# A change to a kernel

A Trainium2 kernel in raw Bass. Each change is traced through the code before it is run; then its result is given, and at the end why.

## The inputs

From the reference program:

~~~python
kernel_name = 'mk_adj_preln_d2_adj_512_d3a94c'
~~~

The reference program's inputs, by name, type and shape:

~~~text
x: float32 [128, 128, 512]
adj: bool [128, 128, 128]
L0_gnn_map_w: float32 [512, 512]
L0_gnn_map_b: float32 [512]
L0_gnn_q_w: float32 [512, 512]
L0_gnn_q_b: float32 [512]
L0_gnn_k_w: float32 [512, 512]
L0_gnn_k_b: float32 [512]
L0_gnn_gcn_map_w: float32 [512, 512]
L0_gnn_gcn_map_b: float32 [512]
L0_gnn_gcn_W: float32 [64, 64]
L1_gnn_Wq: float32 [512, 256]
L1_gnn_Wk: float32 [512, 256]
L1_gnn_Wv: float32 [512, 256]
L1_gnn_Wo: float32 [256, 512]
L1_gnn_bo: float32 [512]
~~~

## The kernel

This version passes the check below. Parts that the changes do not touch are left out, as marked.

~~~python
from contextlib import ExitStack
import numpy as np
import concourse.bass as bass
from concourse import mybir
from concourse.alu_op_type import AluOpType as ALU
ACT = mybir.ActivationFunctionType
AX_X = mybir.AxisListType.X
F32 = mybir.dt.float32
F32R = mybir.dt.float32r
BF16 = mybir.dt.bfloat16
I32 = mybir.dt.int32
U8 = mybir.dt.uint8
P = 128
B, D = 128, 512
KT = D // P
QUAD = 4
GROUPS = B // QUAD
DH = 64
H0, H1 = 8, 4
PAIRS0, PAIRS1 = H0 // 2, H1 // 2
INNER = H1 * DH
HB = 4
VW = DH + 2
# ... lines 24 to 26 left out
SCALE = DH ** -0.5
# ... lines 28 to 32 left out
NEWTON = 3
EXCLUDED = 3e38
LN_OPS = 5 + 4 * NEWTON
NORM_OPS = 3 + 4 * NEWTON
BASE = 2
def count(n):
    return BASE + n
# ... lines 40 to 46 left out
    def link(ins, plain=False):
        ins.then_inc(sem, 1)
        done[0] += 1
        assert done[0] <= total
        if done[0] < total:
            if plain:
                wait_apart(pool, sem, first + done[0], passed)
            else:
                pool.wait_ge(sem, first + done[0])
    return link
def rsqrt_steps(nc, link, y, v, vh, a, minus_half, three_halves):
    tt = nc.gpsimd.tensor_tensor
    link(tt(vh, v, minus_half, ALU.mult), plain=True)
    link(nc.gpsimd.tensor_scalar(y.bitcast(I32), v.bitcast(I32), -0.5, RSQRT_SEED, ALU.mult, ALU.add))
    for _ in range(NEWTON):
        link(tt(a, y, y, ALU.mult))
        link(tt(a, a, vh, ALU.mult))
        link(tt(a, a, three_halves, ALU.add))
        link(tt(y, a, y, ALU.mult))
def row_stats(nc, dve, x, st, bn_done, first, passed):
    nc.vector.bn_stats(st[:, 0:6], x).then_inc(bn_done, 1)
    wait_apart(dve, bn_done, first + 1, passed)
# ... lines 69 to 81 stand in the diff
    ins.then_inc(sem, 1)
def rounds(eng, body, peeled=1):
    pairs = GROUPS // 2
    with eng.Fori(0, pairs - peeled) as i:
        body(i, 0, True, True)
        body(i, 1, True, True)
    for pair in range(pairs - peeled, pairs):
# ... lines 89 to 94 left out
    for kt in range(kts):
# ... lines 96 to 107 left out
def layer0(nc, x, adj, map_w, map_wT, map_b, q_wT, q_b, k_wT, k_b, gmap_w, gmap_b, gcn_WT, x1):
    with ExitStack() as ctx:
        def sb(name, shape, dt=F32):
            return ctx.enter_context(nc.sbuf_tensor(name, shape, dt))
        def bank(name):
            return ctx.enter_context(nc.psum_tensor(name, [P, 512], F32))
        def sem(name):
            return ctx.enter_context(nc.semaphore(name))
        w_hi = {k: sb(f"w{k}_hi", [P, KT, D], F32R) for k in "qkmv"}
        w_lo = {k: sb(f"w{k}_lo", [P, KT, D], F32R) for k in "qkmv"}
# ... lines 118 to 120 left out
        vb = sb("vb", [P, D])
        qb = sb("qb", [P, KT])
        kb = sb("kb", [P, KT])
        bcols = sb("bcols", [P, 4, KT])
        qk = sb("qk", [P, 2 * KT * D + 2 * KT * 2 * D])
        q_sb = qk[:, 0:2 * KT * D].rearrange("p (g b n) -> p g b n", g=2, b=KT)
        k_bd = qk[:, 2 * KT * D:].rearrange("p (g b s n) -> p g b s n", g=2, b=KT, s=2)
        raw = [qk[:, n * KT * D:(n + 1) * KT * D].rearrange("p (k n) -> p k n", k=KT) for n in range(5)]
        raw_mapT, raw_map, raw_q, raw_k, raw_g = raw
        gw_bd = qk[:, 5 * KT * D:5 * KT * D + P]
        gb_rows = qk[:, 5 * KT * D + P:5 * KT * D + P + KT * P].rearrange("p (k n) -> p k n", k=KT)
        hT_hi = sb("hT_hi", [P, KT, QUAD * P], F32R)
        hT_lo = sb("hT_lo", [P, KT, QUAD * P], F32R)
        xg = sb("xg", [P, QUAD, D])
# ... lines 135 to 143 stand in the diff
        mask_u8 = sb("mask_u8", [P, 2, QUAD, P], U8)
        mask = sb("mask", [P, 2, QUAD, P], BF16)
        bound = sb("bound", [P, 2, QUAD])
# ... lines 147 to 151 left out
        epi_st = sb("epi_st", [P, 2, HB])
        xres = sb("xres", [P, 2, D])
        o_sb = sb("o_sb", [P, 2, D])
# ... lines 155 to 161 stand in the diff
        s_ident, prep_zero, prep_mm, prep_hi, prep_lo, prep_bias, prep_done = (
            sem(n) for n in ("s_ident", "prep_zero", "prep_mm", "prep_hi", "prep_lo", "prep_bias", "prep_done"))
        th_ready, tn_ready, pj_ready, s_ready, c_ready, pt_ready, av_ready = pe_sems = [
            sem(n) for n in ("th_ready", "tn_ready", "pj_ready", "s_ready", "c_ready", "pt_ready", "av_ready")]
        relu_done, hhi_done, q_done, ka_done, sq_done, nT_done, exp_done, cpT_done = act_sems = [
            sem(n) for n in ("relu_done", "hhi_done", "q_done", "ka_done", "sq_done", "nT_done", "exp_done", "cpT_done")]
        bn_done, sum_done, n_done, epi_chain, hlo_done, kb_done, m_done, v_done, nbd_done, negmax_done, cp_done = dve_sems = [
            sem(n) for n in ("bn_done", "sum_done", "n_done", "epi_chain", "hlo_done", "kb_done", "m_done", "v_done",
                             "nbd_done", "negmax_done", "cp_done")]
        passed_dve, passed_sp, passed_pool = sem("passed_dve"), sem("passed_sp"), sem("passed_pool")
# ... lines 172 to 177 stand in the diff
        xrt = x.rearrange("(g j) p d -> g j p d", j=QUAD)
        def vslot(par, j):
            return j if j < QUAD - 1 else j + par
        def tiles(t):
            return [t[:, kt, :] for kt in range(KT)]
# ... lines 183 to 193 stand in the diff
                    sp.dma_start(bcols[:, n, :], b.rearrange("(k p) -> p k", p=P)).then_inc(const_loaded, 16)
# ... lines 195 to 200 stand in the diff
                t = 2 * pair + par
                if ahead:
                    wait_apart(sp, relu_done, count(QUAD * (t + 2)), passed_sp)
                    sp.dma_start(xg[:], xt[t + 2]).then_inc(x_loaded, 16)
                    wait_apart(sp, mask_ready, count(t + 1), passed_sp)
                    sp.dma_start(mask_u8[:, par], adjt[t + 2]).then_inc(mask_loaded[par], 16)
                def load_residual(j):
                    wait_apart(sp, res_done, count(QUAD * t + j - 1), passed_sp)
                    sp.dma_start(xres[:, j % 2], xrt[t, j]).then_inc(xres_loaded[j % 2], 16)
                load_residual(0)
                for j in range(QUAD):
# ... lines 212 to 214 left out
                    sp.dma_start(x1t[t, j], o_sb[:, j % 2]).then_inc(o_stored[j % 2], 16)
            rounds(sp, body)
            for n in range(2):
                sp.wait_ge(o_stored[n], BASE + 16 * (B // 2))
        @block.gpsimd
        def _(pool):
            for s in (*pool_sems, *o_stored):
                pool.sem_inc(s, BASE)
            nc.gpsimd.memset(gw_bd, 0.0).then_inc(prep_zero, 1)
# ... lines 224 to 235 stand in the diff
                pool.wait_ge(s_ready, count(2 * QUAD * (t - 1)) if not isinstance(t, int) or t else BASE)
                wait_apart(pool, epi_chain, count(EPI_OPS * 2 * QUAD * (t - 1)) if not isinstance(t, int) or t else BASE, passed_pool)
                nc.gpsimd.tensor_scalar(bound[:, par, :], mask_u8[:, par, :, 0], EXCLUDED, THRESHOLD, ALU.mult, ALU.add)
# ... lines 239 to 245 stand in the diff
                link = chained(pool, norm_chain, count(NORM_OPS * (QUAD * g + j)), NORM_OPS, passed_pool)
                link(nc.gpsimd.tensor_scalar(n2, n2, NORM_EPS2, None, ALU.max))
                rsqrt_steps(nc, link, r, n2, vh, a, consts[:, 0], consts[:, 1])
            def add_residual(t, j):
# ... lines 250 to 259 stand in the diff
                t = 2 * pair + par
                for u in range(8):
                    if u == 0:
                        head_norms(t, 3)
                    if proj and u == 0:
                        convert_mask(pair + par, 1 - par)
                    if proj and u in (5, 6, 7):
                        head_norms(t + 1, u - 5)
                    if ahead and u in (1, 2, 4, 5):
                        factors(t + 2, (1, 2, 4, 5).index(u))
                    if u % 2:
                        add_residual(t, u // 2)
            rounds(pool, body)
        @block.scalar
# ... lines 274 to 285 stand in the diff
                nc.scalar.activation(h[:, j % 2], xg[:, j], ACT.Relu, bias=ln_st[:, j, 11:12],
                                     scale=ln_st[:, j, 10:11]).then_inc(relu_done, 1)
            def hT_high(g, j):
                act.wait_ge(th_ready, count(QUAD * g + j + 1))
                nc.scalar.copy(hT_hi[:, :, j * P:(j + 1) * P],
                               ps_th[:].rearrange("p (k n) -> p k n", k=KT)).then_inc(hhi_done, 1)
            def q_copy(g, par, b):
                act.wait_ge(pj_ready, count(16 * g + 2 * b + 1))
                nc.scalar.activation(q_sb[:, par, b], ps_pj[0][:], ACT.Identity, bias=qb[:, b:b + 1]).then_inc(q_done, 1)
# ... lines 295 to 298 left out
            def square(g, j):
                act.wait_ge(m_done, count(QUAD * g + j + 1))
                act.wait_ge(sum_done, count(QUAD * g + j))
                nc.scalar.activation(sq[:], m_sb[:, j], ACT.Square).then_inc(sq_done, 1)
            def nT_copy(g, j):
                act.wait_ge(tn_ready, count(QUAD * g + j + 1))
                nc.scalar.copy(nT[:, j % 2], ps_tn[:].rearrange("p (k n) -> p k n", k=KT)).then_inc(nT_done, 1)
            def exps(t, u):
# ... lines 307 to 311 left out
                for hh in range(HB):
                    last = nc.scalar.activation(probs[:, hh], ps_s[:, hh * P:(hh + 1) * P], ACT.Exp,
                                                bias=negmax[:, u % 2, hh:hh + 1],
                                                accum_out=zsum[:, u % 2, hh:hh + 1])
                last.then_inc(exp_done, 1)
            def cpT_copy(t, u):
                n = 8 * t + u
# ... lines 319 to 338 stand in the diff
                for u in range(8):
                    if proj and u < KT:
                        q_copy(t + 1, 1 - par, u)
                    cpT_copy(t, u)
                    if ahead and u in (2, 3, 5, 6):
# ... lines 344 to 356 left out
                    if u < 7 or proj:
                        exps(t + (u + 1) // 8, (u + 1) % 8)
            rounds(act, body)
        @block.vector
        def _(dve):
# ... lines 362 to 393 stand in the diff
            def hT_low(g, j):
                dve.wait_ge(hhi_done, count(QUAD * g + j + 1))
                cols = slice(j * P, (j + 1) * P)
                nc.vector.tensor_tensor(hT_lo[:, :, cols], ps_th[:].rearrange("p (k n) -> p k n", k=KT),
                                        hT_hi[:, :, cols].bitcast(F32), ALU.subtract).then_inc(hlo_done, 1)
            def k_copy(g, par, b):
                dve.wait_ge(pj_ready, count(16 * g + 2 * b + 2))
                nc.vector.tensor_scalar(k_bd[DH:P, par, b, 1], ps_pj[1][DH:P, :], kb[DH:P, b:b + 1], None,
                                        ALU.add).then_inc(kb_done, 1)
# ... lines 403 to 405 left out
            def v_copy(g, par, j):
                dve.wait_ge(pj_ready, count(16 * g + 8 + 2 * j + 2))
                dst = v_sb[:, vslot(par, j), 0:H0 * VW].rearrange("p (h c) -> p h c", h=H0)[:, :, 0:DH]
                nc.vector.tensor_tensor(dst, ps_pj[1][:].rearrange("p (h c) -> p h c", h=H0),
                                        vb[:].rearrange("p (h c) -> p h c", h=H0), ALU.add).then_inc(v_done, 1)
            def head_sums(g, j):
                dve.wait_ge(sq_done, count(QUAD * g + j + 1))
                nc.vector.tensor_reduce(norm_st[:, 0], sq[:].rearrange("p (h c) -> p h c", h=H0), AX_X,
                                        ALU.add).then_inc(sum_done, 1)
            def normalise(g, j):
                heads = m_sb[:, j].rearrange("p (h c) -> p h c", h=H0)
                dve.wait_ge(norm_chain, count(NORM_OPS * (QUAD * g + j + 1)))
                nc.vector.tensor_tensor(heads, heads, norm_st[:, 1].unsqueeze(2).to_broadcast([P, H0, DH]),
                                        ALU.mult).then_inc(n_done, 1)
            def nT_blocks(g, j):
                dve.wait_ge(nT_done, count(QUAD * g + j + 1))
                nc.vector.tensor_copy(nT_bd[0:DH, j % 2, :, 0], nT[0:DH, j % 2])
                nc.vector.tensor_copy(nT_bd[DH:P, j % 2, :, 1], nT[DH:P, j % 2]).then_inc(nbd_done, 1)
# ... lines 424 to 434 left out
            def epilogue(t, u):
                n = 8 * t + u
                j, half = u // 2, u % 2
                first = count(EPI_OPS * n)
# ... lines 439 to 441 left out
                nc.vector.tensor_tensor(den, av[:, :, DH], zsum[:, u % 2], ALU.add).then_inc(epi_chain, 1)
                dve.wait_ge(epi_chain, first + 1)
                nc.vector.reciprocal(rec, den).then_inc(epi_chain, 1)
                dve.wait_ge(epi_chain, first + 2)
                if half == 0:
                    dve.wait_ge(o_stored[j % 2], BASE + 16 * (2 * t + j // 2))
                dst = o_sb[:, j % 2, half * HB * DH:(half + 1) * HB * DH].rearrange("p (h c) -> p h c", h=HB)
                nc.vector.scalar_tensor_tensor(dst, av[:, :, 0:DH], 0.0, rec.unsqueeze(2).to_broadcast([P, HB, DH]),
# ... lines 450 to 468 stand in the diff
                dve.wait_ge(mask_ready, count(t + 1))
                for u in range(8):
                    select_similar(t, par, u)
                    if ahead and u in (1, 2, 4, 5):
                        stats(t + 2, (1, 2, 4, 5).index(u))
# ... lines 474 to 492 left out
                    if ahead and u >= 4:
                        hT_low(t + 2, u - 4)
                    if u < 7 or proj:
                        row_max(t + (u + 1) // 8, (u + 1) % 8)
            rounds(dve, body)
        @block.tensor
# ... lines 499 to 533 stand in the diff
                for kt in range(KT):
                    mm = nc.tensor.transpose(ps_th[:, kt * P:(kt + 1) * P], h[:, j % 2, kt * P:(kt + 1) * P], ident[:])
                mm.then_inc(th_ready, 1)
            def n_transpose(g, j):
                pe.wait_ge(n_done, count(QUAD * g + j + 1))
                pe.wait_ge(nT_done, count(QUAD * g + j))
                for kt in range(KT):
                    mm = nc.tensor.transpose(ps_tn[:, kt * P:(kt + 1) * P], m_sb[:, j, kt * P:(kt + 1) * P], ident[:])
                mm.then_inc(tn_ready, 1)
            def by_channel(kind, b, out):
                cols = slice(b * P, (b + 1) * P)
                split_products(nc.tensor, out, lambda k: w_hi[kind][:, k, cols], lambda k: w_lo[kind][:, k, cols],
                               lambda k: hT_hi[:, k, :], lambda k: hT_lo[:, k, :], KT).then_inc(pj_ready, 1)
            def by_node(kind, j, out):
                cols = slice(j * P, (j + 1) * P)
# ... lines 549 to 602 left out
            def prob_transpose(t, u):
# ... lines 604 to 606 left out
                for hh in range(HB):
                    mm = nc.tensor.transpose(ps_pt[:, hh * P:(hh + 1) * P], cprobs[:, hh], ident[:])
                mm.then_inc(pt_ready, 1)
            def weigh_values(t, par, u):
# ... lines 611 to 615 left out
                for hh in range(HB):
                    hd = HB * half + hh
# ... lines 618 to 633 stand in the diff
                for u in range(8):
                    if proj and u < KT:
                        project_q(t + 1, u)
                    if proj and u >= KT:
# ... lines 638 to 655 left out
def layer1(nc, x1, adj, wq, wk, wv, wo, bo, out):
    with ExitStack() as ctx:
        def sb(name, shape, dt=F32):
            return ctx.enter_context(nc.sbuf_tensor("l1_" + name, shape, dt))
        def bank(name):
            return ctx.enter_context(nc.psum_tensor("l1_" + name, [P, 512], F32))
        def sem(name):
            return ctx.enter_context(nc.semaphore("l1_" + name))
        widths = {"q": (KT, INNER), "k": (KT, INNER), "v": (KT, INNER), "o": (PAIRS1, D)}
        w_hi = {k: sb(f"w{k}_hi", [P, *s], F32R) for k, s in widths.items()}
        w_lo = {k: sb(f"w{k}_lo", [P, *s], F32R) for k, s in widths.items()}
        raw = {k: sb(f"w{k}_raw", [P, *s]) for k, s in widths.items()}
# ... lines 668 to 671 left out
        k_bd = sb("k_bd", [P, 2, PAIRS1, 2, QUAD * P])
        v_sb = sb("v_sb", [P, 2, QUAD, INNER])
        hT_hi = sb("hT_hi", [P, 2, KT, QUAD * P], F32R)
        hT_lo = sb("hT_lo", [P, 2, KT, QUAD * P], F32R)
# ... lines 676 to 682 stand in the diff
        zsum = sb("zsum", [P, 2, HB])
        rec = sb("rec", [P, HB])
# ... lines 685 to 691 left out
        ps_s, ps_pt, ps_av, ps_o, ps_th = bank("ps_s"), bank("ps_pt"), bank("ps_av"), bank("ps_o"), bank("ps_th")
        ps_pj = [bank("ps_pj0"), bank("ps_pj1")]
        raw_loaded, bo_loaded = sem("raw_loaded"), sem("bo_loaded")
        x_loaded = [sem(f"x_loaded{j}") for j in range(QUAD)]
        mask_loaded = [sem(f"mask_loaded{n}") for n in range(2)]
        xres_loaded = [sem(f"xres_loaded{n}") for n in range(2)]
        o_stored = [sem(f"o_stored{n}") for n in range(2)]
        s_ident, prep_hi, prep_lo, prep_zero = sem("s_ident"), sem("prep_hi"), sem("prep_lo"), sem("prep_zero")
# ... lines 700 to 703 left out
        bn_done, hlo_done, kb_done, v_done, negmax_done, rec_done, np_done, alo_done, out_done = dve_sems = [
            sem(n) for n in ("bn_done", "hlo_done", "kb_done", "v_done", "negmax_done", "rec_done", "np_done", "alo_done", "out_done")]
        passed_dve, passed_sp, passed_pool = sem("passed_dve"), sem("passed_sp"), sem("passed_pool")
        mask_ready, res_ready, ln_chain = pool_sems = [sem("mask_ready"), sem("res_ready"), sem("ln_chain")]
        xt = x1.rearrange("(g j) p d -> g j p d", j=QUAD)
        xrt = x1.rearrange("(g j) p d -> g j p d", j=QUAD)
        adjt = adj.rearrange("(g j) p d -> g p j d", j=QUAD)
# ... lines 711 to 713 left out
        def _(sp):
# ... lines 715 to 725 left out
            def body(pair, par, proj, ahead):
# ... lines 727 to 734 left out
                for j in range(QUAD):
# ... lines 736 to 741 left out
                    sp.dma_start(outt[t, j], o_sb[:, j % 2]).then_inc(o_stored[j % 2], 16)
            rounds(sp, body, peeled=2)
            for n in range(2):
                sp.wait_ge(o_stored[n], BASE + 16 * (B // 2))
        @block.gpsimd
        def _(pool):
            for s in (*pool_sems, *o_stored):
                pool.sem_inc(s, BASE)
# ... lines 750 to 757 stand in the diff
                wait_apart(pool, s_ready, count(QUAD * (t - 1)) if not isinstance(t, int) or t else BASE, passed_pool)
# ... lines 759 to 776 stand in the diff
        @block.scalar
# ... lines 778 to 786 stand in the diff
                nc.scalar.activation(h[:, j % 2], xg[:, j], ACT.Relu, bias=ln_st[:, j, 11:12],
                                     scale=ln_st[:, j, 10:11]).then_inc(relu_done, 1)
            def hT_high(g, par, j):
                act.wait_ge(th_ready, count(QUAD * g + j + 1))
                nc.scalar.copy(hT_hi[:, par, :, j * P:(j + 1) * P],
                               ps_th[:].rearrange("p (k n) -> p k n", k=KT)).then_inc(hhi_done, 1)
# ... lines 793 to 807 left out
            def npT_copy(t, u):
# ... lines 809 to 811 left out
                nc.scalar.copy(npT[:], ps_pt[:].rearrange("p (h n) -> p h n", h=HB)).then_inc(npT_done, 1)
            def aT_high(t, u):
                n = QUAD * t + u
# ... lines 815 to 827 stand in the diff
                for u in range(QUAD):
                    npT_copy(t, u)
                    if ahead:
                        relu(t + 2, u)
                    if proj:
                        qk_copy(t + 1, 1 - par, u)
                    aT_high(t, u)
                    if u < QUAD - 1 or proj:
                        exps(t + (u + 1) // QUAD, (u + 1) % QUAD)
                    if ahead:
                        hT_high(t + 2, par, u)
            rounds(act, body)
        @block.vector
# ... lines 841 to 850 stand in the diff
            def hT_low(g, par, j):
                dve.wait_ge(hhi_done, count(QUAD * g + j + 1))
                cols = slice(j * P, (j + 1) * P)
                nc.vector.tensor_tensor(hT_lo[:, par, :, cols], ps_th[:].rearrange("p (k n) -> p k n", k=KT),
                                        hT_hi[:, par, :, cols].bitcast(F32), ALU.subtract).then_inc(hlo_done, 1)
            def k_copy(g, par, c):
                dve.wait_ge(qk_ready, count(QUAD * g + c + 1))
                nc.vector.tensor_copy(k_bd[DH:P, par, c // 2, 1], ps_pj[0][DH:P, :]).then_inc(kb_done, 1)
# ... lines 859 to 865 left out
            def normalise(t, u):
                n = QUAD * t + u
                dve.wait_ge(exp_done, count(n + 1))
                nc.vector.reciprocal(rec[:], zsum[:, u % 2]).then_inc(rec_done, 1)
                dve.wait_ge(rec_done, count(n + 1))
                dve.wait_ge(pt_ready, count(n))
                nc.vector.tensor_tensor(nprobs[:], probs[:], rec[:].unsqueeze(2).to_broadcast([P, HB, P]),
                                        ALU.mult).then_inc(np_done, 1)
            def aT_low(t, u):
                n = QUAD * t + u
                dve.wait_ge(ahi_done, count(n + 1))
                nc.vector.tensor_tensor(aT_lo[:], ps_av[:, 0:PAIRS1 * P].rearrange("p (k n) -> p k n", k=PAIRS1),
                                        aT_hi[:].bitcast(F32), ALU.subtract).then_inc(alo_done, 1)
            def add_residual(t, u):
                dve.wait_ge(o_ready, count(QUAD * t + u + 1))
# ... lines 881 to 895 stand in the diff
            def body(pair, par, proj, ahead):
                t = 2 * pair + par
                for u in range(QUAD):
                    if proj:
# ... lines 900 to 910 left out
                    if ahead:
                        hT_low(t + 2, par, u)
                    add_residual(t, u)
            rounds(dve, body, peeled=2)
        @block.tensor
        def _(pe):
# ... lines 917 to 924 stand in the diff
                for kt in range(KT):
                    mm = nc.tensor.transpose(ps_th[:, kt * P:(kt + 1) * P], h[:, j % 2, kt * P:(kt + 1) * P], ident[:])
                mm.then_inc(th_ready, 1)
            def project_qk(g, par, c):
# ... lines 929 to 935 left out
                kind = "qk"[c % 2]
                cols = slice((c // 2) * P, (c // 2 + 1) * P)
# ... lines 938 to 960 left out
            def prob_transpose(t, u):
# ... lines 962 to 964 left out
                for hh in range(HB):
                    mm = nc.tensor.transpose(ps_pt[:, hh * P:(hh + 1) * P], nprobs[:, hh], ident[:])
                mm.then_inc(pt_ready, 1)
            def weigh_values(t, par, u):
# ... lines 969 to 972 left out
                for hh in range(HB):
                    rows = slice(DH * (hh % 2), DH * (hh % 2) + DH)
                    mm = nc.tensor.matmul(ps_av[rows, (hh // 2) * P:(hh // 2 + 1) * P],
                                          v_sb[:, par, u, hh * DH:(hh + 1) * DH], npT[:, hh], start=True, stop=True)
                mm.then_inc(av_ready, 1)
            def project_out(t, u):
                n = QUAD * t + u
                pe.wait_ge(alo_done, count(n + 1))
# ... lines 981 to 992 stand in the diff
                for u in range(QUAD):
                    if proj:
                        project_v(t + 1, 1 - par, u)
                    prob_transpose(t, u)
                    if proj:
                        project_qk(t + 1, 1 - par, u)
                    weigh_values(t, par, u)
                    if u < QUAD - 1:
                        scores(t, par, u + 1)
                    elif proj:
                        scores(t + 1, 1 - par, 0)
                    if ahead:
                        h_transpose(t + 2, u)
                    project_out(t, u)
# ... lines 1007 to 1029 left out
~~~

## The check

Each version is built for the chip and then run in the instruction-level simulator with its race detector on. The run must end, and the outputs must be finite and agree with the reference within bounds. A version can fail by a data race, a semaphore race, a deadlock, NaN or inf, wrong values, a read of memory that it has not written, or a refusal by the build. The simulator fills memory that was never written with NaN and refuses most reads of bytes that still belong to an earlier tile.

## Change 1, to the kernel above

~~~diff
--- before.py
+++ after.py
@@ -69,13 +69,13 @@
     nc.vector.bn_aggr(st[:, 6:8], st[:, 0:6]).then_inc(bn_done, 1)
 def layer_norm_factors(nc, pool, ln_chain, first, passed, st, consts):
     link = chained(pool, ln_chain, first, LN_OPS, passed)
-    mean, var, vh, a = st[:, 6:7], st[:, 7:8], st[:, 8:9], st[:, 9:10]
-    rstd, nbias = st[:, 10:11], st[:, 11:12]
+    mean, var, vh, a, rstd, nbias = (st[:, :, n] for n in range(6, 12))
+    minus_half, three_halves, eps, minus_one = (consts[:, n, 0:st.shape[1]] for n in range(4))
     tt = nc.gpsimd.tensor_tensor
-    link(tt(var, var, consts[:, 2, 0:1], ALU.add))
-    rsqrt_steps(nc, link, rstd, var, vh, a, consts[:, 0, 0:1], consts[:, 1, 0:1])
+    link(tt(var, var, eps, ALU.add))
+    rsqrt_steps(nc, link, rstd, var, vh, a, minus_half, three_halves)
     link(tt(nbias, mean, rstd, ALU.mult))
-    link(tt(nbias, nbias, consts[:, 3, 0:1], ALU.mult))
+    link(tt(nbias, nbias, minus_one, ALU.mult))
 def small_constants(nc, consts, sem):
     for n, value in enumerate((-0.5, 1.5, LN_EPS, -1.0)):
         ins = nc.gpsimd.memset(consts[:, n], value)
@@ -135,9 +135,11 @@
         h = sb("h", [P, 2, D])
         ln_st = sb("ln_st", [P, QUAD, 12])
         m_sb = sb("m_sb", [P, QUAD, D])
+        bias_rows = m_sb[:, 0:2]
         sq = sb("sq", [P, D])
         norm_st = sb("norm_st", [P, 4, H0])
         consts = sb("consts", [P, 4, H0])
+        ones_col = sb("ones_col", [P, 1])
         nT = sb("nT", [P, 2, KT, P])
         nT_bd = sb("nT_bd", [P, 2, KT, 2, P])
         v_sb = sb("v_sb", [P, QUAD + 1, VROW])
@@ -155,7 +157,8 @@
         ps_s, ps_c, ps_pt, ps_av = bank("ps_s"), bank("ps_c"), bank("ps_pt"), bank("ps_av")
         ps_pj = [bank("ps_pj0"), bank("ps_pj1")]
         ps_th, ps_tn = bank("ps_th"), bank("ps_tn")
-        raw_loaded, const_loaded, x_loaded = sem("raw_loaded"), sem("const_loaded"), sem("x_loaded")
+        const_loaded, x_loaded = sem("const_loaded"), sem("x_loaded")
+        mapT_loaded, map_loaded, q_loaded, k_loaded, g_loaded = (sem(f"{n}_loaded") for n in ("mapT", "map", "q", "k", "g"))
         mask_loaded = [sem(f"mask_loaded{n}") for n in range(2)]
         xres_loaded = [sem(f"xres_loaded{n}") for n in range(2)]
         o_stored = [sem(f"o_stored{n}") for n in range(2)]
@@ -172,6 +175,7 @@
         mask_ready, res_done, ln_chain, norm_chain = pool_sems = [
             sem(n) for n in ("mask_ready", "res_done", "ln_chain", "norm_chain")]
         EPI_OPS = 3
+        BIAS_STEPS = 1 + 2 * KT + 4
         xt = x.rearrange("(g j) p d -> g p j d", j=QUAD)
         adjt = adj.rearrange("(g j) p d -> g p j d", j=QUAD)
         x1t = x1.rearrange("(g j) p d -> g j p d", j=QUAD)
@@ -183,11 +187,12 @@
         block = ctx.enter_context(nc.Block())
         @block.sync
         def _(sp):
-            for dst, src in ((raw_mapT, map_wT), (raw_map, map_w), (raw_q, q_wT), (raw_k, k_wT), (raw_g, gmap_w)):
-                sp.dma_start(dst, src.rearrange("(k p) n -> p k n", p=P)).then_inc(raw_loaded, 16)
+            def load_weight(dst, src, loaded):
+                sp.dma_start(dst, src.rearrange("(k p) n -> p k n", p=P)).then_inc(loaded, 16)
             sp.dma_start(xg[:], xt[0]).then_inc(x_loaded, 16)
-            for n in range(2):
-                sp.dma_start(mask_u8[:, n], adjt[n]).then_inc(mask_loaded[n], 16)
+            load_weight(raw_map, map_w, map_loaded)
+            load_weight(raw_q, q_wT, q_loaded)
+            load_weight(raw_k, k_wT, k_loaded)
             sp.dma_start(mb[:], map_b.partition_broadcast(P)).then_inc(const_loaded, 16)
             for n, b in enumerate((map_b, q_b, k_b, gmap_b)):
                 with nc.allow_non_contiguous_dma("512 floats, once"):
@@ -195,6 +200,10 @@
             sp.wait_ge(prep_zero, 2)
             for n in range(2):
                 sp.dma_start(gw_bd[DH * n:DH * n + DH, DH * n:DH * n + DH], gcn_WT).then_inc(const_loaded, 16)
+            load_weight(raw_g, gmap_w, g_loaded)
+            load_weight(raw_mapT, map_wT, mapT_loaded)
+            for n in range(2):
+                sp.dma_start(mask_u8[:, n], adjt[n]).then_inc(mask_loaded[n], 16)
             sp.wait_ge(relu_done, count(QUAD))
             sp.dma_start(xg[:], xt[1]).then_inc(x_loaded, 16)
             def body(pair, par, proj, ahead):
@@ -224,12 +233,9 @@
             identities(nc, pool, ident, negi, NEG0, s_ident)
             nc.gpsimd.memset(nT_bd[:], 0.0)
             nc.gpsimd.memset(v_sb[:], 1.0).then_inc(s_ident, 1)
+            nc.gpsimd.memset(ones_col[:], 1.0)
             small_constants(nc, consts, s_ident)
             pool.wait_ge(s_ident, 4)
-            pool.wait_ge(prep_mm, 2 * KT + KT + 2)
-            pool.wait_ge(prep_lo, 4 * KT)
-            nc.gpsimd.memset(k_bd[DH:P, :, :, 0, :], 0.0).then_inc(prep_done, 1)
-            pool.wait_ge(prep_done, 2)
             def convert_mask(pair, par):
                 t = 2 * pair + par
                 pool.wait_ge(mask_loaded[par], 16 * (pair + 1))
@@ -239,7 +245,12 @@
                 nc.gpsimd.tensor_copy(mask[:, par], mask_u8[:, par]).then_inc(mask_ready, 1)
             def factors(g, j):
                 pool.wait_ge(bn_done, count(2 * (QUAD * g + j + 1)))
-                layer_norm_factors(nc, pool, ln_chain, count(LN_OPS * (QUAD * g + j)), passed_pool, ln_st[:, j], consts)
+                layer_norm_factors(nc, pool, ln_chain, count(LN_OPS * (QUAD * g + j)), passed_pool, ln_st[:, j:j + 1], consts)
+            def group_factors(g):
+                pool.wait_ge(bn_done, count(2 * QUAD * (g + 1)))
+                layer_norm_factors(nc, pool, ln_chain, count(LN_OPS * QUAD * g), passed_pool, ln_st[:], consts)
+                pool.wait_ge(ln_chain, count(LN_OPS * (QUAD * g + 1)))
+                pool.sem_inc(ln_chain, LN_OPS * (QUAD - 1))
             def head_norms(g, j):
                 wait_apart(pool, sum_done, count(QUAD * g + j + 1), passed_pool)
                 n2, r, a, vh = (norm_st[:, n] for n in range(4))
@@ -250,10 +261,14 @@
                 pool.wait_ge(xres_loaded[j % 2], 16 * (2 * t + j // 2 + 1))
                 pool.wait_ge(epi_chain, count(EPI_OPS * (8 * t + 2 * j + 2)))
                 nc.gpsimd.tensor_tensor(o_sb[:, j % 2], o_sb[:, j % 2], xres[:, j % 2], ALU.add).then_inc(res_done, 1)
+            group_factors(0)
             convert_mask(0, 0)
-            for g in range(2):
-                for j in range(QUAD):
-                    factors(g, j)
+            pool.wait_ge(prep_mm, 3 * KT + 2)
+            pool.wait_ge(prep_lo, 4 * KT)
+            pool.wait_ge(mask_ready, count(1))
+            nc.gpsimd.memset(k_bd[DH:P, :, :, 0, :], 0.0).then_inc(prep_done, 1)
+            pool.wait_ge(prep_done, 2)
+            group_factors(1)
             for j in range(3):
                 head_norms(0, j)
             def body(pair, par, proj, ahead):
@@ -274,12 +289,6 @@
         def _(act):
             for s in act_sems:
                 act.sem_inc(s, BASE)
-            for n, kind in enumerate(["q"] * KT + ["k"] * KT + ["v"] * KT):
-                act.wait_ge(prep_mm, n + 1)
-                nc.scalar.activation(w_hi[kind][:, n % KT, :], ps_pj[n % 2][:], ACT.Copy,
-                                     scale=SCALE if kind == "q" else 1.0).then_inc(prep_hi, 1)
-            act.wait_ge(raw_loaded, 16 * 5)
-            nc.scalar.copy(w_hi["m"][:], raw_mapT).then_inc(prep_hi, 1)
             def relu(g, j):
                 act.wait_ge(ln_chain, count(LN_OPS * (QUAD * g + j + 1)))
                 act.wait_ge(th_ready, count(QUAD * g + j - 1))
@@ -319,20 +328,27 @@
                 act.wait_ge(pt_ready, count(n + 1))
                 act.wait_ge(av_ready, count(n))
                 nc.scalar.copy(cpT[:], ps_pt[:].rearrange("p (h n) -> p h n", h=HB)).then_inc(cpT_done, 1)
-            for j in range(QUAD):
-                relu(0, j)
-                hT_high(0, j)
-            act.wait_ge(prep_bias, 7)
+            for n, kind in enumerate(["q"] * KT + ["k"] * KT + ["v"] * KT):
+                if n < QUAD:
+                    relu(0, n)
+                    hT_high(0, n)
+                act.wait_ge(prep_mm, n + 1)
+                nc.scalar.activation(w_hi[kind][:, n % KT, :], ps_pj[n % 2][:], ACT.Copy,
+                                     scale=SCALE if kind == "q" else 1.0).then_inc(prep_hi, 1)
+            act.wait_ge(mapT_loaded, 16)
+            nc.scalar.copy(w_hi["m"][:], raw_mapT).then_inc(prep_hi, 1)
+            act.wait_ge(prep_bias, BIAS_STEPS)
             act.wait_ge(prep_done, 2)
             for b in range(KT):
                 q_copy(0, 0, b)
                 k_copy(0, 0, b)
             for j in range(QUAD):
+                if j < 3:
+                    square(0, j)
                 relu(1, j)
                 hT_high(1, j)
-            for j in range(3):
-                square(0, j)
-            nT_copy(0, 0)
+                if j == 1:
+                    nT_copy(0, 0)
             exps(0, 0)
             def body(pair, par, proj, ahead):
                 t = 2 * pair + par
@@ -362,32 +378,6 @@
             for s in dve_sems:
                 dve.sem_inc(s, BASE)
             nc.vector.memset(gb_rows, 0.0).then_inc(prep_zero, 1)
-            for n, kind in enumerate(["q"] * KT + ["k"] * KT + ["v"] * KT):
-                if n == 0:
-                    dve.wait_ge(const_loaded, 16 * 7)
-                    dve.wait_ge(prep_zero, 2)
-                    for b in range(KT):
-                        ins = nc.vector.tensor_scalar(gb_rows[:, b], gb_rows[:, b], bcols[:, 3, b:b + 1], None, ALU.add)
-                    ins.then_inc(prep_bias, 1)
-                dve.wait_ge(prep_hi, n + 1)
-                nc.vector.scalar_tensor_tensor(w_lo[kind][:, n % KT, :], ps_pj[n % 2][:],
-                                               SCALE if kind == "q" else 1.0,
-                                               w_hi[kind][:, n % KT, :].bitcast(F32), ALU.mult,
-                                               ALU.subtract).then_inc(prep_lo, 1)
-            dve.wait_ge(prep_hi, 3 * KT + 1)
-            for kt in range(KT):
-                nc.vector.tensor_tensor(w_lo["m"][:, kt], raw_mapT[:, kt], w_hi["m"][:, kt].bitcast(F32),
-                                        ALU.subtract).then_inc(prep_lo, 1)
-            dve.wait_ge(prep_mm, 3 * KT + 2)
-            nc.vector.tensor_tensor(qb[:], ps_th[:, 0:KT], bcols[:, 1], ALU.add).then_inc(prep_bias, 1)
-            nc.vector.tensor_tensor(kb[:], ps_th[:, KT:2 * KT], bcols[:, 2], ALU.add).then_inc(prep_bias, 1)
-            dve.wait_ge(prep_bias, 3)
-            nc.vector.tensor_scalar(qb[:], qb[:], SCALE, None, ALU.mult).then_inc(prep_bias, 1)
-            nc.vector.tensor_copy(vb[:], ps_tn[:]).then_inc(prep_bias, 1)
-            dve.wait_ge(prep_bias, 5)
-            dve.wait_ge(prep_lo, 4 * KT)
-            dve.sem_inc(prep_bias, 2)
-            nc.vector.memset(k_bd[0:DH, :, :, 1, :], 0.0).then_inc(prep_done, 1)
             def stats(g, j):
                 dve.wait_ge(x_loaded, 16 * (g + 1))
                 row_stats(nc, dve, xg[:, j], ln_st[:, j], bn_done, count(2 * (QUAD * g + j)), passed_dve)
@@ -450,19 +440,56 @@
                                                ALU.max, ALU.mult).then_inc(epi_chain, 1)
             for j in range(QUAD):
                 stats(0, j)
-                hT_low(0, j)
+            def mapped_bias(row, raw_w, first):
+                nc.vector.tensor_scalar(row, raw_w[:, 0], bcols[:, 0, 0:1], None, ALU.mult).then_inc(prep_bias, 1)
+                for kt in range(1, KT):
+                    dve.wait_ge(prep_bias, first + kt)
+                    nc.vector.scalar_tensor_tensor(row, raw_w[:, kt], bcols[:, 0, kt:kt + 1], row, ALU.mult,
+                                                   ALU.add).then_inc(prep_bias, 1)
+            for n, kind in enumerate(["q"] * KT + ["k"] * KT + ["v"] * KT):
+                if n < QUAD:
+                    hT_low(0, n)
+                dve.wait_ge(prep_hi, n + 1)
+                nc.vector.scalar_tensor_tensor(w_lo[kind][:, n % KT, :], ps_pj[n % 2][:],
+                                               SCALE if kind == "q" else 1.0,
+                                               w_hi[kind][:, n % KT, :].bitcast(F32), ALU.mult,
+                                               ALU.subtract).then_inc(prep_lo, 1)
+                if n == KT:
+                    dve.wait_ge(const_loaded, 16 * 7)
+                    dve.wait_ge(prep_zero, 2)
+                    for b in range(KT):
+                        ins = nc.vector.tensor_scalar(gb_rows[:, b], gb_rows[:, b], bcols[:, 3, b:b + 1], None, ALU.add)
+                    ins.then_inc(prep_bias, 1)
+                    mapped_bias(bias_rows[:, 0], raw_q, 1)
+                if n == KT + 1:
+                    mapped_bias(bias_rows[:, 1], raw_k, 1 + KT)
+            dve.wait_ge(prep_hi, 3 * KT + 1)
+            for kt in range(KT):
+                nc.vector.tensor_tensor(w_lo["m"][:, kt], raw_mapT[:, kt], w_hi["m"][:, kt].bitcast(F32),
+                                        ALU.subtract).then_inc(prep_lo, 1)
+            dve.wait_ge(prep_mm, 3 * KT + 2)
+            nc.vector.tensor_tensor(qb[:], ps_s[:, 0:KT], bcols[:, 1], ALU.add).then_inc(prep_bias, 1)
+            nc.vector.tensor_tensor(kb[:], ps_s[:, KT:2 * KT], bcols[:, 2], ALU.add).then_inc(prep_bias, 1)
+            dve.wait_ge(prep_bias, BIAS_STEPS - 2)
+            nc.vector.tensor_scalar(qb[:], qb[:], SCALE, None, ALU.mult).then_inc(prep_bias, 1)
+            nc.vector.tensor_copy(vb[:], ps_c[:]).then_inc(prep_bias, 1)
+            dve.wait_ge(prep_bias, BIAS_STEPS)
+            dve.wait_ge(prep_lo, 4 * KT)
+            nc.vector.memset(k_bd[0:DH, :, :, 1, :], 0.0).then_inc(prep_done, 1)
             for b in range(KT):
                 k_copy(0, 0, b)
             for j in range(QUAD):
+                stats(1, j)
+            for j in range(QUAD):
+                if 0 < j < 3:
+                    normalise(0, j - 1)
                 m_copy(0, j)
+                if j < 3:
+                    head_sums(0, j)
                 v_copy(0, 0, j)
-                stats(1, j)
                 hT_low(1, j)
-            for j in range(3):
-                head_sums(0, j)
-                if j < 2:
-                    normalise(0, j)
-            nT_blocks(0, 0)
+                if j == 2:
+                    nT_blocks(0, 0)
             row_max(0, 0)
             def body(pair, par, proj, ahead):
                 t = 2 * pair + par
@@ -499,35 +526,6 @@
         def _(pe):
             for s in pe_sems:
                 pe.sem_inc(s, BASE)
-            pe.wait_ge(raw_loaded, 16 * 5)
-            pe.wait_ge(const_loaded, 16 * 7)
-            for n in range(3 * KT):
-                if n >= 2:
-                    pe.wait_ge(prep_lo, n - 1)
-                out = ps_pj[n % 2]
-                rows = slice((n % KT) * P, (n % KT + 1) * P)
-                if n < 2 * KT:
-                    rhs = raw_q if n < KT else raw_k
-                    for mk in range(KT):
-                        mm = nc.tensor.matmul(out[:], raw_map[:, mk, rows], rhs[:, mk, :], start=(mk == 0), stop=(mk == KT - 1))
-                else:
-                    for pr in range(PAIRS0):
-                        mm = nc.tensor.matmul(out[:, pr * P:(pr + 1) * P], raw_g[:, pr, rows], gw_bd, start=True, stop=True)
-                mm.then_inc(prep_mm, 1)
-            for n in range(2 * KT):
-                rhs = raw_q if n < KT else raw_k
-                cols = slice((n % KT) * P, (n % KT + 1) * P)
-                for mk in range(KT):
-                    mm = nc.tensor.matmul(ps_th[:, n:n + 1], rhs[:, mk, cols], bcols[:, 0, mk:mk + 1], start=(mk == 0), stop=(mk == KT - 1))
-            mm.then_inc(prep_mm, 1)
-            pe.wait_ge(prep_bias, 1)
-            for pr in range(PAIRS0):
-                mm = nc.tensor.matmul(ps_tn[:, pr * P:(pr + 1) * P], gb_rows[:, pr, :], gw_bd, start=True, stop=True)
-            mm.then_inc(prep_mm, 1)
-            pe.wait_ge(s_ident, 4)
-            pe.wait_ge(prep_bias, 5)
-            pe.wait_ge(prep_lo, 4 * KT)
-            pe.wait_ge(prep_done, 2)
             def h_transpose(g, j):
                 pe.wait_ge(relu_done, count(QUAD * g + j + 1))
                 pe.wait_ge(hlo_done, count(QUAD * g + j))
@@ -618,16 +616,49 @@
                     mm = nc.tensor.matmul(ps_av[:, hh * P:hh * P + NV], cpT[:, hh],
                                           v_sb[:, vslot(par, j), hd * VW:hd * VW + NV], start=True, stop=True)
                 mm.then_inc(av_ready, 1)
-            for j in range(QUAD):
-                h_transpose(0, j)
+            pe.wait_ge(s_ident, 4)
+            for n in range(3 * KT):
+                if n < QUAD:
+                    h_transpose(0, n)
+                if n == 0:
+                    pe.wait_ge(map_loaded, 16)
+                    pe.wait_ge(q_loaded, 16)
+                if n == KT:
+                    pe.wait_ge(k_loaded, 16)
+                if n == 2 * KT:
+                    pe.wait_ge(g_loaded, 16)
+                    pe.wait_ge(const_loaded, 16 * 7)
+                if n >= 2:
+                    pe.wait_ge(prep_lo, n - 1)
+                out = ps_pj[n % 2]
+                rows = slice((n % KT) * P, (n % KT + 1) * P)
+                if n < 2 * KT:
+                    rhs = raw_q if n < KT else raw_k
+                    for mk in range(KT):
+                        mm = nc.tensor.matmul(out[:], raw_map[:, mk, rows], rhs[:, mk, :], start=(mk == 0), stop=(mk == KT - 1))
+                else:
+                    for pr in range(PAIRS0):
+                        mm = nc.tensor.matmul(out[:, pr * P:(pr + 1) * P], raw_g[:, pr, rows], gw_bd, start=True, stop=True)
+                mm.then_inc(prep_mm, 1)
+            pe.wait_ge(prep_bias, 1 + 2 * KT)
+            for n in range(2 * KT):
+                cols = slice((n % KT) * P, (n % KT + 1) * P)
+                mm = nc.tensor.matmul(ps_s[:, n:n + 1], bias_rows[:, n // KT, cols], ones_col[:], start=True, stop=True)
+            mm.then_inc(prep_mm, 1)
+            for pr in range(PAIRS0):
+                mm = nc.tensor.matmul(ps_c[:, pr * P:(pr + 1) * P], gb_rows[:, pr, :], gw_bd, start=True, stop=True)
+            mm.then_inc(prep_mm, 1)
+            pe.wait_ge(prep_lo, 3 * KT)
             for b in range(KT):
                 project_q(0, b)
                 project_k(0, b)
+            pe.wait_ge(prep_lo, 4 * KT)
             for j in range(QUAD):
                 project_m(0, j)
                 project_v(0, j)
+                if j == 1:
+                    n_transpose(0, 0)
                 h_transpose(1, j)
-            n_transpose(0, 0)
             scores(0, 0, 0)
             def body(pair, par, proj, ahead):
                 t = 2 * pair + par
@@ -676,7 +707,7 @@
         xg = sb("xg", [P, QUAD, D])
         h = sb("h", [P, 2, D])
         ln_st = sb("ln_st", [P, QUAD, 12])
-        consts = sb("consts", [P, 4, 1])
+        consts = sb("consts", [P, 4, QUAD])
         mask_u8 = sb("mask_u8", [P, 2, QUAD, P], U8)
         mask = sb("mask", [P, 2, QUAD, P], BF16)
         negmax = sb("negmax", [P, 2, HB])
@@ -750,8 +781,6 @@
             identities(nc, pool, ident, negi, NEG1, s_ident)
             small_constants(nc, consts, s_ident)
             pool.wait_ge(s_ident, 3)
-            nc.gpsimd.memset(k_bd[:], 0.0).then_inc(prep_zero, 1)
-            pool.wait_ge(bo_loaded, 16)
             def convert_mask(pair, par):
                 t = 2 * pair + par
                 pool.wait_ge(mask_loaded[par], 16 * (pair + 1))
@@ -759,18 +788,23 @@
                 nc.gpsimd.tensor_scalar(mask[:, par], mask_u8[:, par], -1.0, 1.0, ALU.mult, ALU.add).then_inc(mask_ready, 1)
             def factors(g, j):
                 pool.wait_ge(bn_done, count(2 * (QUAD * g + j + 1)))
-                layer_norm_factors(nc, pool, ln_chain, count(LN_OPS * (QUAD * g + j)), passed_pool, ln_st[:, j], consts)
+                layer_norm_factors(nc, pool, ln_chain, count(LN_OPS * (QUAD * g + j)), passed_pool, ln_st[:, j:j + 1], consts)
+            def group_factors(g):
+                pool.wait_ge(bn_done, count(2 * QUAD * (g + 1)))
+                layer_norm_factors(nc, pool, ln_chain, count(LN_OPS * QUAD * g), passed_pool, ln_st[:], consts)
+                pool.wait_ge(ln_chain, count(LN_OPS * (QUAD * g + 1)))
+                pool.sem_inc(ln_chain, LN_OPS * (QUAD - 1))
+            group_factors(0)
             convert_mask(0, 0)
-            for g in range(2):
+            group_factors(1)
+            pool.wait_ge(bo_loaded, 16)
+            def body(pair, par, proj, ahead):
+                t = 2 * pair + par
                 for j in range(QUAD):
-                    factors(g, j)
-            def body(pair, par, proj, ahead):
-                t = 2 * pair + par
-                for j in range(QUAD):
+                    if proj and j == 0:
+                        convert_mask(pair + par, 1 - par)
                     if ahead:
                         factors(t + 2, j)
-                    if proj and j == 1:
-                        convert_mask(pair + par, 1 - par)
                     pool.wait_ge(xres_loaded[j % 2], 16 * (2 * t + j // 2 + 1))
                     nc.gpsimd.tensor_tensor(xres[:, j % 2], xres[:, j % 2], bo_rows[:], ALU.add).then_inc(res_ready, 1)
             rounds(pool, body)
@@ -778,9 +812,6 @@
         def _(act):
             for s in act_sems:
                 act.sem_inc(s, BASE)
-            act.wait_ge(raw_loaded, 16 * 4)
-            for k in "qkvo":
-                nc.scalar.activation(w_hi[k][:], raw[k][:], ACT.Copy, scale=SCALE if k == "q" else 1.0).then_inc(prep_hi, 1)
             def relu(g, j):
                 act.wait_ge(ln_chain, count(LN_OPS * (QUAD * g + j + 1)))
                 act.wait_ge(th_ready, count(QUAD * g + j - 1))
@@ -815,13 +846,17 @@
                 act.wait_ge(av_ready, count(n + 1))
                 act.wait_ge(o_ready, count(n))
                 nc.scalar.copy(aT_hi[:], ps_av[:, 0:PAIRS1 * P].rearrange("p (k n) -> p k n", k=PAIRS1)).then_inc(ahi_done, 1)
-            for g in range(2):
-                for j in range(QUAD):
-                    relu(g, j)
-                    hT_high(g, g, j)
-            act.wait_ge(prep_zero, 1)
+            act.wait_ge(raw_loaded, 16 * 4)
+            for k in "qkvo":
+                nc.scalar.activation(w_hi[k][:], raw[k][:], ACT.Copy, scale=SCALE if k == "q" else 1.0).then_inc(prep_hi, 1)
+            for j in range(QUAD):
+                relu(0, j)
+                hT_high(0, 0, j)
+            act.wait_ge(prep_zero, 2)
             for c in range(QUAD):
                 qk_copy(0, 0, c)
+                relu(1, c)
+                hT_high(1, 1, c)
             exps(0, 0)
             def body(pair, par, proj, ahead):
                 t = 2 * pair + par
@@ -841,10 +876,6 @@
         def _(dve):
             for s in dve_sems:
                 dve.sem_inc(s, BASE)
-            for n, k in enumerate("qkvo"):
-                dve.wait_ge(prep_hi, n + 1)
-                nc.vector.scalar_tensor_tensor(w_lo[k][:], raw[k][:], SCALE if k == "q" else 1.0,
-                                               w_hi[k][:].bitcast(F32), ALU.mult, ALU.subtract).then_inc(prep_lo, 1)
             def stats(g, j):
                 dve.wait_ge(x_loaded[j], 16 * (g + 1))
                 row_stats(nc, dve, xg[:, j], ln_st[:, j], bn_done, count(2 * (QUAD * g + j)), passed_dve)
@@ -881,15 +912,23 @@
                 dve.wait_ge(res_ready, count(QUAD * t + u + 1))
                 dve.wait_ge(o_stored[u % 2], BASE + 16 * (2 * t + u // 2))
                 nc.vector.tensor_tensor(o_sb[:, u % 2], ps_o[:], xres[:, u % 2], ALU.add).then_inc(out_done, 1)
-            for g in range(2):
-                for j in range(QUAD):
-                    stats(g, j)
-                    hT_low(g, g, j)
-            dve.wait_ge(prep_zero, 1)
+            for j in range(QUAD):
+                stats(0, j)
+            nc.vector.memset(k_bd[0:DH, :, :, 1], 0.0)
+            nc.vector.memset(k_bd[DH:P, :, :, 0], 0.0).then_inc(prep_zero, 2)
+            for n, k in enumerate("qkvo"):
+                dve.wait_ge(prep_hi, n + 1)
+                nc.vector.scalar_tensor_tensor(w_lo[k][:], raw[k][:], SCALE if k == "q" else 1.0,
+                                               w_hi[k][:].bitcast(F32), ALU.mult, ALU.subtract).then_inc(prep_lo, 1)
+            for j in range(QUAD):
+                hT_low(0, 0, j)
+            for j in range(QUAD):
+                stats(1, j)
             for j in range(QUAD):
                 if j % 2:
                     k_copy(0, 0, j)
                 v_copy(0, 0, j)
+                hT_low(1, 1, j)
             row_max(0, 0)
             stats(2, 0)
             normalise(0, 0)
@@ -917,8 +956,6 @@
             for s in pe_sems:
                 pe.sem_inc(s, BASE)
             pe.wait_ge(s_ident, 3)
-            pe.wait_ge(prep_lo, 4)
-            pe.wait_ge(prep_zero, 1)
             def h_transpose(g, j):
                 pe.wait_ge(relu_done, count(QUAD * g + j + 1))
                 pe.wait_ge(hlo_done, count(QUAD * g + j))
@@ -981,12 +1018,13 @@
                 pe.wait_ge(out_done, count(n))
                 split_products(nc.tensor, ps_o[:], lambda k: aT_hi[:, k, :], lambda k: aT_lo[:, k, :],
                                lambda k: w_hi["o"][:, k, :], lambda k: w_lo["o"][:, k, :], PAIRS1).then_inc(o_ready, 1)
-            for g in range(2):
-                for j in range(QUAD):
-                    h_transpose(g, j)
+            for j in range(QUAD):
+                h_transpose(0, j)
+            pe.wait_ge(prep_lo, 4)
             for c in range(QUAD):
                 project_qk(0, 0, c)
                 project_v(0, 0, c)
+                h_transpose(1, c)
             scores(0, 0, 0)
             def body(pair, par, proj, ahead):
                 t = 2 * pair + par
~~~

### Trace

**1. Hunks, in order.**
- LayerNorm factors: operands become `[P, n]` slices, with constants `consts[:, n, 0:st.shape[1]]`.
- Layer 0 buffers: `bias_rows` aliases `m_sb[:, 0:2]`; `ones_col` is new; `raw_loaded` splits into five semaphores; `BIAS_STEPS = 13`.
- SP: loads are reordered, masks last.
- Pool: `group_factors` is new; the `k_bd` memset moves later.
- ACT, DVE, PE: preparation interleaves with group 0's LayerNorm. Bias matmuls move from `ps_th`/`ps_tn` to `ps_s`/`ps_c`.
- Layer 1: `consts` widens, `k_bd` zeroing moves to DVE, prologues interleave, `convert_mask` moves to `j == 0`.

**2. Factor shapes.** For a group, `st[:, :, n]` is `[P, 4]` with step 12 and `consts[:, n, 0:4]` is `[P, 4]`. Layer 0's last dim is 8, layer 1's is now `QUAD` = 4. For one row, `ln_st[:, j:j + 1]` gives `[P, 1]`. The bitcast to I32 keeps the 4-byte size. All operands are SBUF, legal for Pool.

**3. `ln_chain` counts.** `LN_OPS` = 17: one add, two seed steps, twelve Newton steps, two last. Group 0 starts at 2 and ends at 19; `wait_ge(ln_chain, 19)` holds, then `sem_inc` adds 51, giving 70 = `count(68)`. Group 1 ends at 87, then 138 = `count(136)`. `factors(2, 0)` starts at `count(136)`, which agrees. `relu(0, 0)` waits for 19, reached only at the seventeenth operation, when all four rows are final. The increment is ordered after it by the wait.

**4. Does DVE read `raw_q` and `raw_k` before they land?** DVE has no wait on `q_loaded`. `mapped_bias` runs at `n == KT`, after `dve.wait_ge(prep_hi, 5)`. That needs ACT's fifth conversion, hence `prep_mm` 5, hence PE past `pe.wait_ge(k_loaded, 16)` and `q_loaded`. The chain supplies the missing wait.

**5. `prep_bias` counts.** The `gb_rows` adds bring it to 1. For `raw_q` with `first` = 1, the multiply gives 2, and waits 2, 3, 4 precede the adds; it ends at 5. For `raw_k` with `first` = 5 the waits are 6, 7, 8 and it ends at 9. PE waits for `1 + 2 * KT` = 9. `qb` and `kb` bring 11 = `BIAS_STEPS - 2`, the scale 12, `vb` 13. Every accumulation on the same rows has its semaphore wait, which matters because the Trainium skill's VectorE page says the DRAIN after every DVE op does not make a same-engine read after a write safe.

**6. Values of the bias.** Row `[p, n]` sums `raw_w[p, kt, n] * bcols[p, 0, kt]`; the matmul with `ones_col` sums over `p`. Columns 0–3 of `ps_s` use `bias_rows[:, 0]`, columns 4–7 use `bias_rows[:, 1]`, matching the `qb` and `kb` reads. Each matmul is its own group, so a later `start` destroys no partial sum. `ones_col` is memset on Pool before the last constant's `s_ident` increment, and PE waits for 4.

**7. Are the aliases overwritten early?** `m_copy` rewrites `m_sb` on DVE, which has passed `prep_mm` 14, so the bias matmuls are complete. In `qk`, `raw_mapT` is columns 0–2047, the same as `q_sb` slot 0. `q_copy` waits `prep_done` 2, and both memsets wait `prep_lo` 16, so the last `raw_mapT` read is over. `k_bd` covers 4096–12287, over `raw_q`, `raw_k`, `raw_g`, `gw_bd`, `gb_rows`; their readers are closed by `prep_mm` 14 on Pool and DVE, since the fourteenth follows `prep_bias` 9.

**8. PSUM reuse.** `project_q` and `project_k` start after `prep_lo` 12, so `ps_pj` is evacuated. `project_m` waits 16 for `w_lo["m"]`. `ps_s` and `ps_c` are read by DVE before `prep_bias` 13; ACT's q copies follow that. The waits within `scores` are left out; its q and k operands can only be ready after those copies. Likewise the removed PE wait on `prep_done` is covered through ACT's copies if `scores` waits for the k copy, which is not printed.

**9. Deadlock in the layer 0 preparation?** Trip 0: DVE runs the four `stats`, Pool makes the factors, ACT does `relu`, PE transposes, ACT does `hT_high`, PE makes `prep_mm` 1, DVE does `hT_low` then `prep_lo` 1. Trip 2's matmul needs `prep_lo` 1. A middle trip, n = 4, needs `const_loaded` 112: `mb`, four `bcols`, two `gw_bd` loads, the last after `prep_zero` 2, both raised early. At n = 11 only `prep_lo` 10 is needed. Pool's `convert_mask` waits only on a load SP can issue.

**10. Deadlock in group 1's prologue?** DVE finishes all `stats(1, j)` first, so `group_factors(1)` proceeds. At j = 0: `m_copy`, ACT `square`, `head_sums`, Pool `head_norms`. At j = 1 DVE normalises row 0 before `m_copy(0, 1)`; PE's `n_transpose(0, 0)` follows `project_v(0, 1)`, whose `ps_pj` use needs the j = 0 `v_copy`. ACT's `nT_copy` follows `hT_high(1, 1)`, and `nT_blocks` comes at j = 2. At j = 3 no `square` or `head_sums` runs on either side. No cycle. `head_sums(0, 1)` overwrites `norm_st[:, 0]` only after `normalise(0, 0)` waited for Pool's chain.

**11. `hT` reuse.** `h_transpose(1, j)` follows `project_m(0, j)` and `project_v(0, j)` on PE; matmuls complete in program order, so `th_ready` also covers reads of columns j.

**12. Layer 1 zeroing.** `.then_inc(prep_zero, 2)` sits on the second memset only; ACT waits 2. Is a compute increment of 2 accepted? The Trainium skill's quick reference says compute semaphores increment by 1, so this is a doubt; whether the builder enforces it is not shown. If accepted, the value reaches 2 exactly. The first memset is earlier on the same strict-FIFO DVE queue. The copies write other blocks of `k_bd`: ACT's lower slot 0, DVE's upper slot 1. PE sees the zeros through `kb_done`, which is later on DVE.

**13. Layer 1 order.** DVE: four `stats`, memsets, `w_lo`, `hT_low(0)`, `stats(1)`, then copies. ACT's weight conversion waits only on loads, so nothing circles. `stats(1)` rewrites `ln_st` after `hT_low(0, 0, 3)`, hence after every `relu(0)`. In the loop, c = 0 to 3 run `project_qk`, `project_v`, `h_transpose(1, c)` with matching copies; `hT` has a slot per parity. Body `convert_mask` at `j == 0` waits `count(4t)` scores, all from groups before t, so no dependency on Pool's later work. `bo_loaded` is still waited before `bo_rows` is read.

**14. Weighing.** No order, count or value fault follows from the printed lines. The riskiest new reads are those of `raw_q` and `raw_k` by DVE, closed by `dve.wait_ge(prep_hi, n + 1)`. The remaining doubts are the increment of 2 and the strided bitcast at build. The forecast is a pass.

Verdict before the run: it passes the check (chance of passing: 79 in 100).

### Result

The version passed the check.

## Why change 1 passed

A near version failed with a data race:

~~~text
RaceCondition: Serialization hazard (Pool instruction with Q7 core 4 writing SBUF partitions 64-79 then Pool instruction with Q7 core 0 writing SBUF partitions 64-79): the earlier instruction is Pool instruction #36 and engine Pool is only synchronized with Pool instructions through #34 when the current instruction issues; two Q7 cores both reading, or both writing, the same 16 SBUF partitions at the same time can corrupt data and hang the Pool engine (seen on trn2 hardware). Make the Pool engine wait for the earlier instruction's completion before it issues the current one.
Earlier instruction:
[cut]
~~~

From that version to this one:

~~~diff
--- before.py
+++ after.py
@@ -266,5 +266,7 @@
             pool.wait_ge(prep_mm, 3 * KT + 2)
             pool.wait_ge(prep_lo, 4 * KT)
+            pool.wait_ge(mask_ready, count(1))
             nc.gpsimd.memset(k_bd[DH:P, :, :, 0, :], 0.0).then_inc(prep_done, 1)
+            pool.wait_ge(prep_done, 2)
             group_factors(1)
             for j in range(3):
@@ -485,8 +487,8 @@
                 if j < 3:
                     head_sums(0, j)
-                if j == 1:
-                    nT_blocks(0, 0)
                 v_copy(0, 0, j)
                 hT_low(1, j)
+                if j == 2:
+                    nT_blocks(0, 0)
             row_max(0, 0)
             def body(pair, par, proj, ahead):
@@ -655,5 +657,5 @@
                 project_m(0, j)
                 project_v(0, j)
-                if j == 2:
+                if j == 1:
                     n_transpose(0, 0)
                 h_transpose(1, j)
~~~

The easiest place to break was the Pool memset of `k_bd[DH:P, :, :, 0, :]`, now issued between `convert_mask(0, 0)` and `group_factors(1)`. It starts at partition 64, so Q7 core 0 writes partitions 64-79. In the instructions around it, which start at partition 0, core 4 writes those partitions. The message states the deciding rule: two cores must not both write the same 16 partitions at once, even to different bytes, so Pool must wait for the earlier instruction's completion.

The near version lacked `pool.wait_ge(mask_ready, count(1))`. Its message has core 4 and then core 0 on partitions 64-79: likely the `tensor_copy` into `mask` as #36, then the memset. This version waits for value 3, raised by that copy. `pool.wait_ge(prep_done, 2)` guards the other side: `prep_done` has two increments, so 2 means the memset finished before `group_factors(1)` writes. A failure on that side alone was not run. The old code followed its memset with the same wait.

The same edit put `n_transpose(0, 0)` at PE's `j == 1` and `nT_blocks(0, 0)` after `hT_low(1, 2)`. In the near version DVE waited for that transpose before `v_copy(0, 0, 1)`, while PE issued it after `project_v(0, 2)`; a cycle is likely if that projection waits for the copy. Its waits are left out (not run).

On a chip. No chip run of this version is shown, and a pass in the simulator leaves that open.

The trace in hindsight. Step 10 got the order of `n_transpose(0, 0)` right, but no step asked which Q7 core writes which partitions. The reasons therefore miss the main risk: step 7 treats the `k_bd` memset only as an alias question.

Step 9 has one false sentence: "Pool's `convert_mask` waits only on a load SP can issue." It also waits on `s_ready` and `epi_chain`; for t = 0 both ask for `BASE`, 2, which the engines' opening `sem_inc` supplies, so no deadlock follows.

Step 8 rests on left-out waits in `scores`, as it says; step 10's `ps_pj` claim rests on left-out waits of `project_v`, without saying so. The result settles, for the build and the simulator, the doubts about `.then_inc(prep_zero, 2)` and the strided bitcast.

To carry over. When a Pool instruction starting at partition 64 moves among Pool instructions starting at 0, check for a completion wait before it and after it, even where the buffers are disjoint.
